# A change to a kernel

A Trainium2 kernel in Tile. Each change is traced through the code before it is run; then its result is given, and at the end why.

## The inputs

From the reference program:

~~~python
kernel_name = 'mk_sandwich_d2_jaxref_r8_67a172'
~~~

The reference program's inputs, by name, type and shape:

~~~text
L0_attn_x: float32 [16, 256, 128]
L0_attn_wq: float32 [128, 128]
L0_attn_wkv: float32 [256, 128]
L0_attn_wo: float32 [128, 128]
L0_attn_gamma: float32 [128]
L0_attn_beta: float32 [128]
L0_ffn_in_proj_w: float32 [384, 128]
L0_ffn_in_proj_b: float32 [384]
L0_ffn_out_w: float32 [128, 128]
L0_ffn_out_b: float32 [128]
L0_ffn_ln1_g: float32 [128]
L0_ffn_ln1_b: float32 [128]
L0_ffn_router_w: float32 [8, 128]
L0_ffn_router_b: float32 [8]
L0_ffn_w1: float32 [8, 128, 128]
L0_ffn_b1: float32 [8, 128]
L0_ffn_w2: float32 [8, 128, 128]
L0_ffn_b2: float32 [8, 128]
L0_ffn_ln2_g: float32 [128]
L0_ffn_ln2_b: float32 [128]
L1_attn_ln_g: float32 [128]
L1_attn_ln_b: float32 [128]
L1_attn_W_in: float32 [128, 256]
L1_attn_conv_w: float32 [128, 1, 4]
L1_attn_conv_b: float32 [128]
L1_attn_dt_w: float32 [128, 128]
L1_attn_dt_b: float32 [128]
L1_attn_B_w: float32 [128, 16]
L1_attn_C_w: float32 [128, 16]
L1_attn_log_A: float32 [128]
L1_attn_D_param: float32 [128]
L1_attn_W_out: float32 [128, 128]
L1_ffn_w1_w: float32 [512, 128]
L1_ffn_w1_s: float32 [512]
L1_ffn_w2_w: float32 [512, 128]
L1_ffn_w2_s: float32 [512]
L1_ffn_h1_w: float32 [512, 512]
L1_ffn_h1_s: float32 [512]
L1_ffn_h2_w: float32 [512, 512]
L1_ffn_h2_s: float32 [512]
L1_ffn_w3_w: float32 [128, 512]
L1_ffn_w3_s: float32 [128]
~~~

## The kernel

This version passes the check below. Parts that the changes do not touch are left out, as marked.

~~~python
import math
from contextlib import ExitStack, contextmanager
import concourse.bass as bass
import concourse.tile as tile
from concourse import mybir
from concourse.masks import make_identity
from concourse._compat import with_exitstack
F32 = mybir.dt.float32
F32R = mybir.dt.float32r
I32 = mybir.dt.int32
BF16 = mybir.dt.bfloat16
AF = mybir.ActivationFunctionType
ALU = mybir.AluOpType
AX = mybir.AxisListType
PSUM = bass.MemoryType.PSUM
P = 128
NS = 16
# ... lines 18 to 20 left out
NE = 8
DS = 16
KC = 4
G = 4
NG = NS // G
GN = G * P
EPS = 1e-5
BIG = 1e30
BK = 32
def bc(ap, dims):
    return bass.AP(ap.tensor, ap.offset, [list(ap.ap[0])] + [list(d) for d in dims])
@with_exitstack
def sandwich_kernel(ctx: ExitStack, tc: tile.TileContext, I: dict, out: bass.AP):
    nc = tc.nc
    V, S, PL, PE = nc.vector, nc.scalar, nc.gpsimd, nc.tensor
    x = I["x"]
    const = ctx.enter_context(tc.tile_pool(name="const", bufs=1))
    w_pool = [None]
    small = ctx.enter_context(tc.tile_pool(name="small", bufs=4))
    ps_mm = ctx.enter_context(tc.tile_pool(name="ps_mm", bufs=5, space=PSUM))
    ps_sc = ctx.enter_context(tc.tile_pool(name="ps_sc", bufs=2, space=PSUM))
    ps_x = ctx.enter_context(tc.tile_pool(name="ps_x", bufs=1, space=PSUM))
    def mm_tile():
        return ps_mm.tile([P, GN], F32, tag="mm", name="mm")
# ... lines 45 to 51 left out
    X = const.tile([P, 2, NS, P], F32, name="X")
# ... lines 53 to 57 left out
    ident = const.tile([P, P], F32, name="ident")
# ... lines 59 to 61 left out
    def load(name, shape=None, src=None, q=None, pool=None):
        pool = pool or w_pool[0]
        src = I[name] if src is None else src
        t = pool.tile(list(shape or src.shape), F32, name="c_" + name)
        (q or nc.sync).dma_start(out=t, in_=src)
        return t
    def load_row(name):
        n = I[name].shape[0]
        return load(name, [P, n], I[name].partition_broadcast(P))
    def load_col(name):
        return load(name, [P, 1], I[name].rearrange("(p o) -> p o", o=1))
    def pool(name, bufs=1, side="left", space=None):
        kw = {} if space is None else {"space": space}
        return tc.tile_pool(name=name, bufs=bufs, side=side, reuse_waits="tile", **kw)
    def weave(jobs, every=1, newest_first=False):
        jobs, active, t = list(jobs), [], 0
        while jobs or active:
            if jobs and t % every == 0:
                active.append(jobs.pop(0))
            for g in active[::-1] if newest_first else list(active):
                try:
                    next(g)
                except StopIteration:
                    active.remove(g)
            t += 1
            yield
    def run(jobs, done):
        jobs = list(jobs)
        while jobs:
            for job in list(jobs):
                name, before, g = job
                if done.issuperset(before):
                    mark = next(g, 0)
                    done.add(name if mark == 0 else mark)
                    if mark == 0:
                        jobs.remove(job)
    def keep(v, base, ch, pattern):
        PL.affine_select(
            out=v, in_=v, compare_op=ALU.is_ge, fill=0.0, base=base, pattern=pattern, channel_multiplier=ch
        )
    def row(t, n=G):
        return bc(t, [[0, n], [1, P]])
    def moments(st, n, rs=None):
        m, var, t, r = (small.tile([P, n], F32, tag=f"{x}{n}", name=f"{x}{n}") for x in ("mom", "var", "tmp", "rs"))
        rs = r if rs is None else rs
        V.tensor_tensor(t, st[:, :, 1], st[:, :, 4], ALU.subtract)
# ... lines 108 to 112 left out
        PL.tensor_scalar(rs, var, 1.0, EPS, ALU.mult, ALU.add)
        PL.tensor_tensor(rs, rs, mhalf[:, :n], ALU.pow)
        return m, var, rs
    def stats(src):
        n = len(src)
        st = small.tile([P, n, 6], F32, tag=f"st{n}", name="st")
        for i in range(n):
            V.bn_stats(st[:, i, :], src[i])
        if n > 4:
            return moments(st, n)
        mv = small.tile([P, n, 2], F32, tag=f"mv{n}", name="mv")
        for i in range(n):
            V.bn_aggr(mv[:, i, :], st[:, i, :])
        rs = small.tile([P, n], F32, tag=f"rs{n}", name="rs")
        PL.tensor_scalar(rs, mv[:, :, 1], 1.0, EPS, ALU.mult, ALU.add)
        PL.tensor_tensor(rs, rs, mhalf[:, :n], ALU.pow)
        return mv[:, :, 0], mv[:, :, 1], rs
    def apply_norm(dst, src, m, k, on_act=False):
        n = len(src)
        if on_act:
            nm = small.tile([P, n], F32, tag=f"nm{n}", name="nm")
            V.scalar_tensor_tensor(nm, m, -1.0, k, ALU.mult, ALU.mult)
        for i in range(n):
            if on_act:
                S.activation(dst[:, i, :], src[i], AF.Identity, bias=nm[:, i : i + 1], scale=k[:, i : i + 1])
            else:
                V.tensor_scalar(dst[:, i, :], src[i], m[:, i : i + 1], k[:, i : i + 1], ALU.subtract, ALU.mult)
    def blocks(t):
        return [t[:, i, :] for i in range(t.shape[1])]
    def norm(dst, src, on_act=False):
        m, _, rs = stats(blocks(src))
        apply_norm(dst, blocks(src), m, rs, on_act)
    def affine(t, g_row, b_row):
        PL.tensor_tensor(t, t, row(g_row), ALU.mult)
        PL.tensor_tensor(t, t, row(b_row), ALU.add)
    def transposed(src):
        ps = mm_tile()
        for i in range(G):
            PE.transpose(ps[:, i * P : (i + 1) * P], src[:, i, :], ident)
# ... lines 152 to 154 left out
    def flat(t):
        return t.rearrange("p g d -> p (g d)")
    def residual(c, g, y, src=None):
        xs = X[:, c, g * G : (g + 1) * G, :]
        norm(y, y if src is None else src, on_act=True)
        PL.tensor_tensor(xs, xs, y, ALU.add)
    def block_mask(pool, size):
        t = pool.tile([P, P // size], F32, name="of_block")
        PL.memset(t, 1.0)
        keep(t, 0, 1, [[-size, P // size]])
        keep(t, size - 1, -1, [[size, P // size]])
        return t
    def head_mask(pool):
        heads = pool.tile([P, 2, 8], F32, name="heads")
        PL.memset(heads, 1.0)
        keep(heads, 0, 1, [[-64, 2], [-HD, 8]])
        keep(heads, HD - 1, -1, [[64, 2], [HD, 8]])
        t = pool.tile([P, 8], F32, name="of_head")
        V.tensor_reduce(t, heads.rearrange("p r h -> p h r"), AX.X, ALU.max)
        return t
    def block_ident(pool):
        one = pool.tile([P, BK], F32, name="id32")
        V.tensor_reduce(one, ident.rearrange("p (r i) -> p i r", i=BK), AX.X, ALU.max)
        four = pool.tile([P, 4, BK], BF16, name="id4")
        V.tensor_copy(four, bc(one, [[0, 4], [1, BK]]))
        return one, four
    qk_scale = 1.0 / math.sqrt(HD)
# ... lines 182 to 187 stand in the diff
    TW = {"tw1T": (1, 4 * P), "tw2T": (1, 4 * P), "th1T": (4, 4 * P), "th2T": (4, 4 * P), "tw3T": (4, P)}
    def tern_src(n):
        return I[n].rearrange("(k p) o -> p k o", p=P)
    tmp = ExitStack()
    tmp_pool = tmp.enter_context(pool("tmp"))
    raw = tmp_pool.tile([P, 3 * GN + 8 * GN], F32, name="raw")
    o = 0
    for n, (k, w) in TW.items():
        for i in range(0, k, max(1, GN // w)):
            nc.sync.dma_start(
                out=raw[:, o : o + GN].rearrange("p (k o) -> p k o", o=w), in_=tern_src(n)[:, i : i + GN // w, :]
            )
            o += GN
    of_block = block_mask(const, BK)
    of_head = head_mask(const)
    id32, id4 = block_ident(const)
    early = const.tile([P, 1], F32, name="early")
    V.tensor_reduce(early, id32[:, 0:WIN], AX.X, ALU.max)
    oow_f = tmp_pool.tile([P, 4, QW], F32, name="oow_f")
    PL.memset(oow_f, 1.0)
    keep(oow_f, 0, 1, [[-BK, 4], [0, QW]])
    keep(oow_f, BK - 1, -1, [[BK, 4], [0, QW]])
    keep(oow_f, -1, -1, [[BK, 4], [1, QW]])
    keep(oow_f, WIN, 1, [[-BK, 4], [-1, QW]])
    oow1 = tmp_pool.tile([P, QW], F32, name="oow1")
    V.tensor_reduce(oow1, oow_f.rearrange("p r q -> p q r"), AX.X, ALU.max)
    oow = const.tile([P, QW], BF16, name="oow")
    V.tensor_scalar(oow, oow1, 1.0, BIG, ALU.subtract, ALU.mult)
    ahead = [None] * NG
    def first_stats(g):
        tiles = [X[:, c, g * G + i, :] for c in range(2) for i in range(G)]
        m, _, rs = stats(tiles)
        ahead[g] = [(m[:, c * G : (c + 1) * G], rs[:, c * G : (c + 1) * G]) for c in range(2)]
    for g in range(NG):
        first_stats(g)
    bits = const.tile([P, 1], I32, name="bits")
    any_bit = raw[:, 0:GN].bitcast(I32)
    for i in range(1, 11):
        V.tensor_tensor(any_bit, any_bit, raw[:, i * GN : (i + 1) * GN].bitcast(I32), ALU.bitwise_or)
    V.tensor_scalar(any_bit, any_bit, 0xFFF, None, ALU.bitwise_and)
    V.tensor_reduce(bits[:, 0:1], any_bit, AX.X, ALU.max)
    rest = const.tile([P, 2], F32, name="rest")
    V.tensor_copy(rest[:, 0:1], bits[:, 0:1])
    ps = mm_tile()
    PE.transpose(ps[0:1, :P], rest[:, 0:1], ident)
    V.tensor_reduce(rest[0:1, 1:2], ps[0:1, :P], AX.X, ALU.max)
    V.tensor_copy(bits[0:1, 0:1], rest[0:1, 1:2])
    tmp.close()
    with_rest = nc.values_load(bits[0:1, 0:1], min_val=0, max_val=0xFFF)
    def layers(exact):
        done = set()
        stacks = {n: ExitStack() for n in ("w", "a", "b", "h0", "m", "c", "d")}
        B_w = C_w = C_rep = W_in = W_out = conv_b = D_col = conv_w = dtB_w = dt_b = elsewhere = gamma = beta = half_of = inT = outT = in_b = ln_g = ln_b = m_in = m_out = m_same = mg = negA = s1 = s2 = sh1 = sh2 = s3 = same = same_block = x_b = None
        wc = stacks["w"].enter_context(pool("wc"))
        ag, ad = (stacks["a"].enter_context(pool(n, b)) for n, b in (("ag", 2), ("ad", 3)))
        bh0 = stacks["h0"].enter_context(pool("bh0", 1, "right"))
        ba = stacks["h0"].enter_context(pool("ba", 2, "right"))
        carry = ag.tile([P, NS // 2, 4, 2, HD], F32, name="carry", bufs=1)
        def scores(qe, kT, tau, s, r):
            rows = slice(r * 64, (r + 1) * 64)
            ps = sc_tile()[:, : 8 * QW].rearrange("p (h q) -> p h q", q=QW)
            PE.matmul(
                ps,
                lhsT=id4.rearrange("p j i -> p (j i)"),
                rhs=bc(oow, [[0, 8], [1, QW]]),
# ... lines 253 to 267 left out
            S.activation(tau[:, o : o + 8 * QW], ps.rearrange("p h q -> p (h q)"), AF.Sigmoid, scale=qk_scale)
# ... lines 269 to 280 left out
        def gather(ps, msgT, c, pair):
            m1 = ad.tile([P, 2, 4, 8, HD], F32, tag="m1", name="m1", bufs=2)
# ... lines 283 to 285 left out
            else:
                first = m1[:, 0, :, 0::4, :]
# ... lines 288 to 292 left out
        def front(c, g, u):
            n0 = g * G
# ... lines 295 to 297 left out
            m, rs = ahead[g][c]
# ... lines 299 to 357 left out
        def tail(c, g, u):
# ... lines 359 to 363 left out
            m, _, rs = stats(blocks(y))
# ... lines 365 to 368 left out
            m, _, rs = stats(blocks(y))
            yield
            apply_norm(y, blocks(y), m, rs, on_act=True)
            xs = X[:, c, g * G : (g + 1) * G, :]
            PL.tensor_tensor(xs, xs, y, ALU.add)
            yield
        def window_attention():
            index = [(c, g) for c in range(2) for g in range(NG)]
# ... lines 377 to 386 left out
            before = None
            for n in range(2 * len(units) + 1):
# ... lines 389 to 411 left out
                before = now
# ... lines 413 to 420 left out
        xb_h, xT_h = [], []
        def cross_tiles(pool):
            xb_h.append(pool.tile([P, NS, P], F32, name="xb"))
            xT_h.append(pool.tile([P, P, NS], F32, name="xTh"))
        cross_tiles(bh0)
        def cross_front(c, g):
            n0 = g * G
            xin = [X[:, c, n0 + i, :] for i in range(G)]
            m, _, rs = stats(xin)
# ... lines 430 to 474 left out
        def cross_scores(u, r):
            if r == 0:
                u["at"] = ba.tile([P, 2, 2, 8, BK], F32, tag="at", name="at")
# ... lines 478 to 509 left out
        def cross_values(u):
            at, ve = u["at"], u["ve"]
# ... lines 512 to 548 left out
        def cross_attention():
# ... lines 550 to 552 left out
            for n in range(16 + 2):
# ... lines 554 to 556 left out
                if n + 1 < 16:
                    if n == 7:
                        while not done.issuperset([("K", 1, g) for g in range(NG)]):
# ... lines 560 to 565 left out
                yield ("X", 0) if n == 9 else None
# ... lines 567 to 574 left out
        def constants():
            nonlocal B_w, C_w, C_rep, W_in, W_out, conv_b, D_col, conv_w, dtB_w, dt_b, elsewhere, gamma, beta, half_of, inT, outT, in_b, ln_g, ln_b, m_in, m_out, m_same, mg, negA, s1, s2, sh1, sh2, s3, same, same_block, x_b
            w_pool[0] = wc
            gamma, beta = load_row("gamma"), load_row("beta")
            inT, outT = load("inT"), load("outT")
            in_b = load("in_b", [P, 3], I["in_b"].rearrange("(k p) -> p k", p=P))
            x_b = load_row("out_b")
            ln_g, ln_b = load_col("ln_g"), load_col("ln_b")
            W_in = load("W_in")
            conv_w = load("conv_w")
            conv_b, D_col = load_col("conv_b"), load_col("D")
            dt_b = load_row("dt_b")
            dtB_w = wc.tile([P, P + DS], F32, name="dtB_w")
            nc.sync.dma_start(out=dtB_w[:, 0:P], in_=I["dt_w"])
            nc.sync.dma_start(out=dtB_w[:, P:], in_=I["B_w"])
            B_w, C_w = load("B_w"), load("C_w")
            W_out = load("W_out")
            s1, s2, sh1, sh2 = (load(n) for n in ("s1", "s2", "sh1", "sh2"))
            s3 = load_col("s3")
            negA = load_row("log_A")
            for _ in range(6):
                yield
            bv = ag.tile([P, P], F32, name="bv", bufs=1)
            V.tensor_copy(bv, bc(in_b[:, 2:3], [[0, P]]))
            ps = mm_tile()
# ... lines 600 to 602 left out
            V.tensor_copy(same_block, bc(of_block, [[1, 4], [0, HD]]))
            half_of = wc.tile([P, 2], F32, name="half_of")
            V.tensor_reduce(half_of, id32.rearrange("p (a b) -> p a b", b=NS), AX.X, ALU.max)
            elsewhere = wc.tile([P, 2, NS], BF16, name="elsewhere")
            V.tensor_scalar(elsewhere, bc(half_of, [[1, 2], [0, NS]]), 1.0, BIG, ALU.subtract, ALU.mult)
# ... lines 608 to 610 left out
            S.activation(negA, negA, AF.Exp)
            V.tensor_scalar(negA, negA, -1.0, None, ALU.mult)
            min_f = ag.tile([P, 4, P], F32, name="min_f", bufs=1)
            mout_f = ag.tile([P, 4 * 64 + P], F32, name="mout_f", bufs=1)
# ... lines 615 to 618 left out
            for i, h in enumerate(HALF):
                nb, w = P // (2 * h), 2 * h
                if h > 1:
                    v = min_f[:, i, :].rearrange("p (b x) -> p b x", x=w)
                    keep(v, -1, 1, [[-w, nb], [-1, w]])
                    keep(v, h - 1, -1, [[w, nb], [0, w]])
                v = mout_f[:, 64 * i : 64 * i + 64].rearrange("p (b y) -> p b y", y=h)
                keep(v, -h, 1, [[-w, nb], [0, h]])
                keep(v, h, -1, [[w, nb], [1, h]])
                v = mg[:, i, :].rearrange("p (b y) -> p b y", y=h)
                keep(v, 0, 1, [[-w, nb], [0, h]])
                keep(v, h - 1, -1, [[w, nb], [0, h]])
            v = min_f[:, 3, :].rearrange("p (n x) -> p n x", x=TS)
            keep(v, -1, 1, [[-TS, 8], [-1, TS]])
            keep(v, TS - 1, -1, [[TS, 8], [0, TS]])
            v = mout_f[:, 256:].rearrange("p (n x) -> p n x", x=TS)
            keep(v, 0, 1, [[-TS, 8], [0, TS]])
            keep(v, 0, -1, [[TS, 8], [1, TS]])
            same = wc.tile([P, 8], F32, name="same")
            PL.memset(same, 1.0)
            keep(same, 0, 1, [[-TS, 8]])
            keep(same, TS - 1, -1, [[TS, 8]])
            m_in = wc.tile([P, 4, P], F32R, name="m_in")
            m_out = wc.tile([P, 4 * 64 + P], F32R, name="m_out")
            m_same = wc.tile([P, 8, TS], F32R, name="m_same")
            V.tensor_copy(flat(m_in), flat(min_f))
            V.tensor_copy(m_out, mout_f)
            V.tensor_copy(m_same, bc(same, [[1, 8], [0, TS]]))
            C_rep = wc.tile([P, 8, DS], F32, name="C_rep")
            V.tensor_copy(C_rep, bc(C_w, [[0, 8], [1, DS]]))
            C_rep = flat(C_rep)
# ... lines 650 to 667 stand in the diff
            b2p = wm.tile([2 * NE, P], F32R, name="b2p")
            b2l = wm.tile([2 * NE, P], F32, name="b2l")
            is_hi = wm.tile([2 * NE, 2], F32, name="is_hi")
            PL.memset(is_hi, 1.0)
            keep(is_hi[:, 0:1], NE - 1, -1, [[0, 1]])
            V.tensor_scalar(is_hi[:, 1:2], is_hi[:, 0:1], -1.0, 1.0, ALU.mult, ALU.add)
            V.tensor_copy(b2p, b2)
# ... lines 675 to 692 stand in the diff
                    else:
# ... lines 694 to 725 stand in the diff
            of_e = [[1, NS], [0, NE]]
            V.tensor_tensor(
                pb, ps[:, : NS * NE].rearrange("p (i e) -> p i e", e=NE), bc(rout_b, [[0, NS], [1, NE]]), ALU.add
            )
            V.tensor_reduce(r1, pb, AX.X, ALU.max)
            V.tensor_tensor(pb, pb, bc(r1, of_e), ALU.subtract)
            S.activation(flat(pb), flat(pb), AF.Exp)
            yield
            V.tensor_reduce(r1, pb, AX.X, ALU.add)
            V.reciprocal(r1, r1)
            V.tensor_tensor(pb, pb, bc(r1, of_e), ALU.mult)
            for i in range(NS):
                V.max(v[:, i, :], pb[:, i, :])
            second = bc(v[:, 0, 1:2], [[8, NS], [0, NE]])
            V.tensor_tensor(gt, pb, second, ALU.is_gt)
            V.tensor_tensor(q, pb, second, ALU.is_equal)
            V.tensor_reduce(r1, gt, AX.X, ALU.add)
            V.tensor_tensor_scan(flat(cnt), flat(after_first), flat(q), 0.0, ALU.mult, ALU.add)
            V.tensor_tensor(cnt, cnt, bc(r1, of_e), ALU.add)
# ... lines 745 to 802 stand in the diff
        def third_part():
            nonlocal b2, bg, bd, x_tail, states, rs_h
            stacks["h0"].close()
            b2, bg, bd = (stacks["c"].enter_context(pool(n, b, "right")) for n, b in (("b2", 2), ("bg", 1), ("bd", 1)))
            x_tail = b2.tile([P, NS, KC - 1], F32, name="x_tail", bufs=1)
            states = b2.tile([P, 2, P], F32, name="states", bufs=1)
            rs_h = [b2.tile([P, NS], F32, name=f"rs_h{c}", bufs=1) for c in range(2)]
            PL.memset(x_tail, 0.0)
            yield
        def ssm_in(c, g):
            n0 = g * G
            if g % 2 == 0:
                for of, t in ((xs_q, "xs"), (sz_q, "sz")):
                    of[c, g // 2] = b2.tile([P, 8, P], F32, tag=t, name=t)
            xin = [X[:, c, n0 + i, :] for i in range(G)]
            m, var, rs = stats(xin)
            V.tensor_copy(rs_h[c][:, n0 : n0 + G], rs)
            k = small.tile([P, G], F32, tag="k4", name="k4")
            V.tensor_tensor(k, rs, rs, ALU.mult)
# ... lines 822 to 824 left out
            V.tensor_tensor(k, k, rs, ALU.mult)
            yield
            xl = bg.tile([P, G, P], F32, tag="xl", name="xl", bufs=1)
            apply_norm(xl, xin, m, k)
# ... lines 829 to 831 left out
            S.activation(flat(xT), ps, AF.Identity, bias=ln_b, scale=ln_g)
            yield
            xp = bg.tile([P, G, KC - 1 + P], F32, tag="xp", name="xp")
            ps = mm_tile()
            PE.matmul(ps, lhsT=W_in[:, 0:P], rhs=flat(xT), start=True, stop=True)
            PL.tensor_copy(xp[:, :, 0 : KC - 1], x_tail[:, n0 : n0 + G, :])
            S.copy(xp[:, :, KC - 1 :], ps.rearrange("p (g t) -> p g t", t=P))
            if c == 0:
                PL.tensor_copy(x_tail[:, n0 : n0 + G, :], xp[:, :, P : P + KC - 1])
            ps = mm_tile()
            PE.matmul(ps, lhsT=W_in[:, P : 2 * P], rhs=flat(xT), start=True, stop=True)
            th = bg.tile([P, GN], F32, tag="th", name="th")
            S.activation(th, ps, AF.Tanh)
            V.scalar_tensor_tensor(flat(sz_q[c, g // 2][:, n0 % 8 : n0 % 8 + G, :]), th, 1.0, ps, ALU.add, ALU.mult)
# ... lines 846 to 850 left out
            th = bg.tile([P, GN], F32, tag="th", name="th")
            S.activation(th, flat(cv), AF.Tanh)
# ... lines 853 to 863 left out
        def ssm_quad(c, quad, q):
            sz = sz_q[c, q][:, :, quad * 64 : quad * 64 + 64]
            xs = xs_q[c, q][:, quad * 4 : quad * 4 + 4, :]
            xs_k = flat(xs)
            pd = [sc_tile() for _ in range(2)]
            v = bd.tile([P, 2, 2, P], F32, tag="sp_v", name="sp_v")
            for i in range(4):
                o = pd[i // 2][:, (i % 2) * 144 : (i % 2) * 144 + 144]
                PE.matmul(o, lhsT=xs[:, i, :], rhs=dtB_w, start=True, stop=True)
                if i % 2:
                    V.tensor_tensor(
                        v[:, i // 2], bc(pd[i // 2], [[144, 2], [1, P]]), bc(dt_b, [[0, 2], [1, P]]), ALU.add
                    )
            v = v.rearrange("p a b d -> p (a b d)")
            Bm = bd.tile([P, 4, 8, DS], F32, tag="Bm", name="Bm", bufs=2)
            for i in range(2):
                V.tensor_tensor(
                    Bm[:, 2 * i : 2 * i + 2, :, :],
                    bc(pd[i][:, P:], [[144, 2], [0, 8], [1, DS]]),
                    bc(same, [[0, 2], [1, 8], [0, DS]]),
                    ALU.mult,
                )
            ps = mm_tile()
            PE.matmul(ps[0:DS, :], lhsT=B_w, rhs=xs_k, start=True, stop=True)
            BT = bd.tile([DS, 4, P], F32, tag="BT", name="BT")
            S.copy(flat(BT), ps[0:DS, :])
            ps = mm_tile()
            PE.matmul(ps, lhsT=C_rep, rhs=xs_k, start=True, stop=True)
            CT = bd.tile([DS, 4, P], F32, tag="CT", name="CT")
            S.copy(flat(CT), ps[0:DS, :])
            Cm = bd.tile([P, 4, P], F32, tag="Cm", name="Cm", bufs=2)
            V.tensor_tensor(
                Cm.rearrange("p k (n t) -> p k n t", t=TS),
                ps.rearrange("p (k n t) -> p k n t", n=8, t=TS),
                bc(same, [[0, 4], [1, 8], [0, TS]]),
# ... lines 899 to 951 left out
            E = bd.tile([P, 4, 384], F32, tag="E", name="E")
# ... lines 953 to 969 left out
            first = c == 0 and quad == 0
# ... lines 971 to 1009 left out
        def ssm_out(c, g):
            n0 = g * G
# ... lines 1012 to 1021 left out
            m, _, rs = stats(blocks(y))
            yield
            apply_norm(y, blocks(y), m, rs, on_act=True)
            xs = X[:, c, n0 : n0 + G, :]
            PL.tensor_tensor(xs, xs, y, ALU.add)
            yield
        d1 = None
        def fourth_part():
            nonlocal d1
            stacks["m"].close()
            d1 = stacks["d"].enter_context(pool("d1"))
            yield
        def ffn(c, g):
            n0 = g * G
            xin = [X[:, c, n0 + i, :] for i in range(G)]
            m, _, rs = stats(xin)
            yield
            xn = g_tile(d1, "xn")
            apply_norm(xn, xin, m, rs)
            yield
            ps = transposed(xn)
            if exact:
                xh, xl = (d1.tile([P, GN], F32R, tag=t, name=t) for t in ("xh", "xl"))
                S.copy(xh, ps)
                V.tensor_tensor(xl, ps, xh.bitcast(F32), ALU.subtract)
                parts = [[xh, xl]]
            else:
                xT = g_tile(d1, "xT")
                S.copy(flat(xT), ps)
                parts = [[flat(xT)]]
            yield
            def product(ps, w, o, parts):
                n = len(parts) * len(parts[0])
                i = 0
                for k, xs in enumerate(parts):
                    for xp in xs:
                        PE.matmul(ps, lhsT=w[:, k, o * P : (o + 1) * P], rhs=xp, start=(i == 0), stop=(i == n - 1))
                        i += 1
            def layer(tag, bufs, unit, parts):
                if exact:
                    hi, lo = (d1.tile([P, 4, GN], F32R, tag=tag + t, name=tag + t, bufs=bufs) for t in "hl")
                    for o in range(4):
                        f = d1.tile([P, GN], F32, tag="f", name="f", bufs=2)
                        unit(o, f, parts)
                        if o % 2:
                            V.tensor_copy(hi[:, o, :], f)
                            PL.tensor_tensor(lo[:, o, :], f, hi[:, o, :].bitcast(F32), ALU.subtract)
                        else:
                            S.copy(hi[:, o, :], f)
                            V.tensor_tensor(lo[:, o, :], f, hi[:, o, :].bitcast(F32), ALU.subtract)
                    return [[hi[:, k, :], lo[:, k, :]] for k in range(4)]
                f = d1.tile([P, 4, GN], F32, tag=tag + "h", name=tag, bufs=bufs)
# ... lines 1074 to 1076 left out
            def gate(o, f, parts):
                pa, pb = mm_tile(), mm_tile()
                product(pa, tw["tw1T"], o, parts)
                product(pb, tw["tw2T"], o, parts)
                a = d1.tile([P, GN], F32, tag="a", name="a")
                S.activation(a, pa, AF.Tanh, scale=s1[:, o : o + 1])
                V.scalar_tensor_tensor(a, a, 1.0, pa, ALU.add, ALU.mult)
                V.scalar_tensor_tensor(f, pb, s2[:, o : o + 1], a, ALU.mult, ALU.mult)
            def hidden(wn, sc):
                def unit(o, f, parts):
                    ps = mm_tile()
                    product(ps, tw[wn], o, parts)
                    S.activation(f, ps, AF.Gelu, scale=sc[:, o : o + 1])
# ... lines 1090 to 1092 left out
            yield ("F2", c, g)
# ... lines 1094 to 1100 left out
            ps = mm_tile()
            product(ps, tw["tw3T"], 0, parts)
            yT = g_tile(d1, "xT")
            S.activation(flat(yT), ps, AF.Identity, scale=s3)
            yield
            ps = transposed(yT)
            po = blocks(ps.rearrange("p (j c) -> p j c", c=P))
            m, _, rs = stats(po)
            yield
            y = g_tile(d1, "y")
            apply_norm(y, po, m, rs, on_act=True)
            xs = X[:, c, n0 : n0 + G, :]
            PL.tensor_tensor(xs, xs, y, ALU.add)
            nc.sync.dma_start(
                out=out[n0 : n0 + G, c * P : (c + 1) * P, :].rearrange("n t d -> t n d"),
                in_=X[:, c, n0 : n0 + G, :],
            )
            yield
        groups = [(c, g) for c in range(2) for g in range(NG)]
        quads = [("Q", c, q, i) for c in range(2) for q in range(2) for i in range(2)]
        jobs = [("W", (), window_attention()), ("C", (), constants())]
# ... lines 1122 to 1142 stand in the diff
    with tc.If(with_rest < 1) as is_exact:
        layers(True)
    with is_exact.Else():
        layers(False)
def _arrays(d):
    import numpy as np
    f = lambda name: np.asarray(d[name])
    wkv = f("L0_attn_wkv").reshape(NH, 2, HD, P)
    a, b, s, t = "L0_attn_", "L0_ffn_", "L1_attn_", "L1_ffn_"
    got = {
        "x": f(a + "x"),
        "wqT": f(a + "wq").T,
        "wkT": wkv[:, 0].reshape(P, P).T,
        "wvT": wkv[:, 1].reshape(P, P).T,
        "woT": f(a + "wo").T,
        "gamma": f(a + "gamma"),
        "beta": f(a + "beta"),
        "inT": f(b + "in_proj_w").T,
        "in_b": f(b + "in_proj_b"),
        "outT": f(b + "out_w").T,
        "out_b": f(b + "out_b"),
        "ln1_g": f(b + "ln1_g"),
        "ln1_b": f(b + "ln1_b"),
        "ln2_g": f(b + "ln2_g"),
# ... lines 1167 to 1175 stand in the diff
        "W_in": f(s + "W_in"),
        "conv_w": f(s + "conv_w").reshape(P, KC),
        "conv_b": f(s + "conv_b"),
        "dt_w": f(s + "dt_w"),
        "dt_b": f(s + "dt_b"),
        "B_w": f(s + "B_w"),
        "C_w": f(s + "C_w"),
        "log_A": f(s + "log_A"),
        "D": f(s + "D_param"),
        "W_out": f(s + "W_out"),
        "tw1T": f(t + "w1_w").T,
        "tw2T": f(t + "w2_w").T,
        "th1T": f(t + "h1_w").T,
        "th2T": f(t + "h2_w").T,
        "tw3T": f(t + "w3_w").T,
        "s1": f(t + "w1_s").reshape(4, P).T,
        "s2": f(t + "w2_s").reshape(4, P).T,
        "sh1": f(t + "h1_s").reshape(4, P).T,
        "sh2": f(t + "h2_s").reshape(4, P).T,
        "s3": f(t + "w3_s"),
    }
    return {k: np.ascontiguousarray(v) for k, v in got.items()}
def kernel(**inputs):
    import concourse.bacc as bacc
    from concourse.bass_utils import run_bass_kernel_spmd
# ... lines 1201 to 1205 left out
    out = nc.dram_tensor("out_0", (NS, 2 * P, P), F32, kind="ExternalOutput").ap()
# ... lines 1207 to 1210 left out
~~~

## The check

Each version is built for the chip and then run in the instruction-level simulator with its race detector on. The run must end, and the outputs must be finite and agree with the reference within bounds. A version can fail by a data race, a semaphore race, a deadlock, NaN or inf, wrong values, a read of memory that it has not written, or a refusal by the build. The simulator fills memory that was never written with NaN and refuses most reads of bytes that still belong to an earlier tile. Tile gives a tile its slot at its first write; tiles of one tag take their slots in the order in which the code first writes them, while other ready work may be reordered; a deadlock over slots is found when the kernel is built.

## Change 1, to the kernel above

~~~diff
--- before.py
+++ after.py
@@ -182,6 +182,7 @@
     QW = BK + WIN
     QS = P + WIN
     TS = 16
+    NT = NS + NE - 2
     HALF = (8, 4, 2, 1)
     w_pool[0] = const
     wqT, wkT, wvT, woT = (load(n, q=nc.scalar) for n in ("wqT", "wkT", "wvT", "woT"))
@@ -650,18 +651,16 @@
             yield
         def second_part():
             nonlocal tw_pool, wm, bh1, bm
-            nonlocal routT, rout_b, ln1_g, ln1_b, ln2_g, ln2_b, w1T, w2T, b1T, b2p, of_expert, after_first
+            nonlocal routT, rout_b, ln1_g, ln1_b, ln2_g, ln2_b, b1, b2p, after_first, after_first_n, earlier, ones, iota, row_f, h_dram, o_dram
             stacks["a"].close()
             tw_pool = stacks["b"].enter_context(pool("tw"))
             wm, bh1, bm = (stacks["m"].enter_context(pool(n, b)) for n, b in (("wm", 1), ("bh1", 1), ("bm", 2)))
             cross_tiles(bh1)
             w_pool[0] = wm
             routT, rout_b = load("routT"), load_row("rout_b")
-            ln1_g, ln1_b = load_col("ln1_g"), load_col("ln1_b")
+            ln1_g, ln1_b = load_row("ln1_g"), load_row("ln1_b")
             ln2_g, ln2_b = load_row("ln2_g"), load_row("ln2_b")
-            w1T = load("w1T", [P, NE, P], I["w1T"].rearrange("e i o -> i e o"), nc.gpsimd)
-            w2T = load("w2T", [P, NE, P], I["w2T"].rearrange("e i o -> i e o"), nc.gpsimd)
-            b1T = load("b1T")
+            b1 = load("b1")
             b2 = wm.tile([2 * NE, P], F32, name="b2")
             for i in range(2):
                 nc.gpsimd.dma_start(out=b2[i * NE : (i + 1) * NE, :], in_=I["b2"])
@@ -675,18 +674,41 @@
             V.tensor_tensor(b2l, b2, b2p.bitcast(F32), ALU.subtract)
             V.tensor_scalar(b2l, b2l, is_hi[:, 1:2], None, ALU.mult)
             V.scalar_tensor_tensor(b2p, b2p.bitcast(F32), is_hi[:, 0:1], b2l, ALU.mult, ALU.add)
-            of_expert = wm.tile([NE, NE, P], BF16, name="of_expert")
-            V.tensor_copy(of_expert, bc(ident[0:NE, 0:NE], [[1, NE], [0, P]]))
             after_first = wm.tile([P, NS, NE], F32, name="after_first")
             PL.memset(after_first, 1.0)
             PL.memset(after_first[:, :, 0:1], 0.0)
+            after_first_n = wm.tile([P, NE, NS], F32, name="after_first_n")
+            PL.memset(after_first_n, 1.0)
+            PL.memset(after_first_n[:, :, 0:1], 0.0)
+            earlier_f = wm.tile([P, P], F32, name="earlier_f")
+            PL.memset(earlier_f, 1.0)
+            keep(earlier_f, -1, -1, [[1, P]])
+            earlier = wm.tile([P, P], BF16, name="earlier")
+            V.tensor_copy(earlier, earlier_f)
+            ones = wm.tile([P, P], BF16, name="ones")
+            V.memset(ones, 1.0)
+            iota_i = wm.tile([P, P], I32, name="iota_i")
+            PL.iota(iota_i, [[1, P]], base=0, channel_multiplier=0)
+            iota = wm.tile([P, P], BF16, name="iota")
+            V.tensor_copy(iota, iota_i)
+            of_row = wm.tile([P, 1], I32, name="of_row")
+            PL.iota(of_row, [[0, 1]], base=0, channel_multiplier=1)
+            row_f = wm.tile([P, 2], F32, name="row_f")
+            V.tensor_copy(row_f[:, 0:1], of_row)
+            V.tensor_scalar(of_row, of_row, NE - 1, None, ALU.bitwise_and)
+            V.tensor_copy(row_f[:, 1:2], of_row)
+            h_dram, o_dram = (
+                [stacks["m"].enter_context(tc.tile_pool(name=f"{n}{c}", bufs=1, space=bass.MemoryType.DRAM)).tile(
+                    [k * P, P], F32, name=f"{n}{c}") for c in range(2)]
+                for n, k in (("hd", NS), ("od", NT))
+            )
             yield
         def ternary():
             for n, (k, o) in TW.items():
                 w = tw[n] = tw_pool.tile([P, k, o], F32R if exact else F32, name="w_" + n)
                 for i in range(k):
                     if exact:
-                        t = bm.tile([P, 4 * P], F32, tag="raw", name="raw")[:, :o]
+                        t = bm.tile([P, 4 * P], F32, tag="hs", name="raw", bufs=3)[:, :o]
                         nc.sync.dma_start(out=t, in_=tern_src(n)[:, i, :])
                         yield
                         PL.tensor_copy(w[:, i, :], t)
@@ -694,32 +716,36 @@
                         nc.sync.dma_start(out=w[:, i, :], in_=tern_src(n)[:, i, :])
         tw_pool = wm = bh1 = bm = None
         tw = {}
-        routT = rout_b = ln1_g = ln1_b = ln2_g = ln2_b = w1T = w2T = b1T = b2p = of_expert = after_first = None
-        hT_h, mask_h = {}, {}
-        def before_experts(c, g):
+        routT = rout_b = ln1_g = ln1_b = ln2_g = ln2_b = b1 = b2p = after_first = after_first_n = None
+        earlier = ones = iota = row_f = h_dram = o_dram = None
+        slot_h, from_h, of_h, b1_h, hot_h = {}, {}, {}, {}, {}
+        def h_rows(c, g):
+            return h_dram[c][g * GN : (g + 1) * GN, :].rearrange("(n p) d -> p n d", p=P)
+        def before_experts(c, g, logits):
             n0 = g * G
             ps = mm_tile()
             for i in range(G):
                 PE.matmul(ps[:, i * P : (i + 1) * P], lhsT=xT_h[c][:, :, n0 + i], rhs=outT, start=True, stop=True)
-            h = bm.tile([P, G, P], F32, tag="h", name="h")
-            V.tensor_tensor(h, ps.rearrange("p (n d) -> p n d", d=P), xb_h[c][:, n0 : n0 + G, :], ALU.add)
+            h = xb_h[c][:, n0 : n0 + G, :]
+            V.tensor_tensor(h, ps.rearrange("p (n d) -> p n d", d=P), h, ALU.add)
             m, _, rs = stats(blocks(h))
             yield
-            apply_norm(h, blocks(h), m, rs)
+            for i in range(G):
+                V.scalar_tensor_tensor(h[:, i, :], h[:, i, :], m[:, i : i + 1], ln1_g, ALU.subtract, ALU.mult)
+                V.scalar_tensor_tensor(h[:, i, :], h[:, i, :], rs[:, i : i + 1], ln1_b, ALU.mult, ALU.add)
+            nc.sync.dma_start(out=h_rows(c, g), in_=h)
             yield
             ps = transposed(h)
-            hT = hT_h[c, g] = bm.tile([P, GN], F32, tag="hT", name="hT", bufs=NG + 1)
-            S.activation(hT, ps, AF.Identity, bias=ln1_b, scale=ln1_g)
+            hT = bm.tile([P, GN], F32, tag="hsT", name="hT", bufs=2)
+            S.copy(hT, ps)
+            for i in range(G):
+                o = (n0 + i) * NE
+                PE.matmul(logits[:, o : o + NE], lhsT=hT[:, i * P : (i + 1) * P], rhs=routT, start=True, stop=True)
         def route(c):
-            yield from weave([before_experts(c, g) for g in range(NG)])
-            ps = mm_tile()
-            for i in range(NS):
-                PE.matmul(
-                    ps[:, i * NE : (i + 1) * NE], lhsT=hT_h[c, i // G][:, i % G * P : (i % G + 1) * P], rhs=routT,
-                    start=True, stop=True,
-                )
+            ps = ps_x.tile([P, GN], F32, tag="acc", name="logits")
+            yield from weave([before_experts(c, g, ps) for g in range(NG)])
             pb, q, gt, sel, cnt, v = (
-                small.tile([P, NS, NE], F32, tag="r_" + n, name="r_" + n, bufs=1)
+                bm.tile([P, NS, NE], F32, tag="r_" + n, name="r_" + n, bufs=1)
                 for n in ("pb", "q", "gt", "sel", "cnt", "v")
             )
             r1 = small.tile([P, NS], F32, tag="r1", name="r1")
@@ -745,58 +771,150 @@
             V.scalar_tensor_tensor(sel, cnt, 2.0, q, ALU.is_le, ALU.mult)
             V.tensor_tensor(sel, sel, gt, ALU.add)
             V.tensor_tensor_scan(flat(cnt), flat(after_first), flat(sel), 0.0, ALU.mult, ALU.add)
-            mask = mask_h[c] = small.tile([P, NS, 2, NE], F32, tag="mask", name="mask", bufs=1)
-            for k in range(2):
-                V.scalar_tensor_tensor(mask[:, :, k, :], cnt, 2.0, sel, ALU.is_equal, ALU.mult)
-            yield
-        def experts(c, g):
+            mask = bm.tile([P, NS, NE], BF16, tag="mask", name="mask", bufs=1)
+            V.scalar_tensor_tensor(mask, cnt, 2.0, sel, ALU.is_equal, ALU.mult)
+            yield
+            mask_e = mask.rearrange("p n e -> p e n")
+            ps = mm_tile()
+            PE.matmul(ps[:, 0:P], lhsT=earlier, rhs=mask_e, start=True, stop=True)
+            PE.matmul(ps[:, P : 2 * P], lhsT=ones, rhs=mask_e, start=True, stop=True)
+            upto, all_n = (ps[:, i * P : (i + 1) * P] for i in range(2))
+            at = bm.tile([P, NE, NS], F32, tag="r_at", name="r_at", bufs=1)
+            V.tensor_tensor_scan(flat(at), flat(after_first_n), all_n, 0.0, ALU.mult, ALU.add)
+            ti = bm.tile([P, NE], I32, tag="r_ti", name="r_ti", bufs=1)
+            V.tensor_scalar(ti, bc(at[:, 0, NS - 1 :], [[NS, NE]]), P - 1.0, None, ALU.add)
+            V.tensor_scalar(ti, ti, 7, None, ALU.logical_shift_right)
+            te = bm.tile([P, 2, NE], F32, tag="r_te", name="r_te", bufs=1)
+            V.tensor_copy(te[:, 0, :], ti)
+            V.tensor_tensor_scan(te[:, 1, :], bc(after_first[:, 0, 1:2], [[0, NE]]), te[:, 0, :], 0.0, ALU.mult, ALU.add)
+            V.tensor_tensor(flat(at), flat(at), all_n, ALU.subtract)
+            V.tensor_tensor(flat(at), flat(at), upto, ALU.add)
+            V.tensor_tensor(te[:, 0, :], te[:, 1, :], te[:, 0, :], ALU.subtract)
+            V.scalar_tensor_tensor(at, bc(te[:, 0, :], [[1, NE], [0, NS]]), float(P), at, ALU.mult, ALU.add)
+            V.tensor_tensor(at, at, mask_e, ALU.mult)
+            V.tensor_reduce(r1, at.rearrange("p e n -> p n e"), AX.X, ALU.add)
+            slot = slot_h[c] = small.tile([P, NS], I32, tag="slot", name="slot", bufs=2)
+            V.tensor_copy(slot, r1)
+            ge = bm.tile([P, NT, NE], F32, tag="r_ge", name="r_ge", bufs=1)
+            V.tensor_tensor(ge, bc(iota, [[1, NT], [0, NE]]), bc(te[:, 1, :], [[0, NT], [1, NE]]), ALU.is_ge)
+            et = bm.tile([P, NT], F32, tag="r_et", name="r_et", bufs=1)
+            V.tensor_reduce(et, ge, AX.X, ALU.add)
+            V.tensor_scalar(et, et, NE - 1.0, None, ALU.min)
+            of = of_h[c] = small.tile([1, NT], I32, tag="of", name="of", bufs=2)
+            V.tensor_copy(of, et[0:1, :])
+            hot = hot_h[c] = small.tile([2 * NE, NT], F32R, tag="hot", name="hot", bufs=2)
+            V.tensor_scalar(hot, et[: 2 * NE, :], row_f[: 2 * NE, 1:2], None, ALU.is_equal)
+            yield
+            lh = bm.tile([P, 2, NS], I32, tag="r_lh", name="r_lh", bufs=1)
+            V.tensor_scalar(lh[:, 0, :], slot, P - 1, None, ALU.bitwise_and)
+            V.tensor_scalar(lh[:, 1, :], slot, 7, None, ALU.logical_shift_right)
+            lhb = bm.tile([P, 2, NS], BF16, tag="r_lhb", name="r_lhb", bufs=1)
+            V.tensor_copy(lhb, lh)
+            place = bm.tile([P, NS, P], BF16, tag="place", name="place", bufs=1)
+            V.tensor_tensor(place, bc(iota, [[0, NS], [1, P]]), bc(lhb[:, 0, :], [[1, NS], [0, P]]), ALU.is_equal)
+            number = bm.tile([P, 2, NS, NT], BF16, tag="number", name="number", bufs=1)
+            in_tile = number[:, 0]
+            V.tensor_tensor(in_tile, bc(iota, [[0, NS], [1, NT]]), bc(lhb[:, 1, :], [[1, NS], [0, NT]]), ALU.is_equal)
+            V.tensor_tensor(number[:, 1], in_tile, bc(iota, [[1, NS], [0, NT]]), ALU.mult)
+            V.tensor_scalar(in_tile, in_tile, row_f[:, 0:1], None, ALU.mult)
+            ps = mm_tile()
+            PE.matmul(ps[:, P : P + NT], lhsT=b1, rhs=hot[:NE, :].bitcast(F32), start=True, stop=True)
+            bias = b1_h[c] = small.tile([P, NT], F32, tag="b1", name="b1", bufs=2)
+            V.tensor_copy(bias, ps[:, P : P + NT])
+            ps = mm_tile()
+            po = ps[:, : 2 * NT].rearrange("p (k t) -> p k t", t=NT)
+            for i in range(NS):
+                PE.matmul(po, lhsT=place[:, i, :], rhs=number[:, 0:2, i, :], start=(i == 0), stop=(i == NS - 1))
+            low = bm.tile([P, NT], F32, tag="r_low", name="r_low", bufs=1)
+            V.tensor_copy(low, po[:, 0, :])
+            fr = from_h[c] = small.tile([P, NT], I32, tag="from", name="from", bufs=2)
+            V.scalar_tensor_tensor(fr, po[:, 1, :], float(P), low, ALU.mult, ALU.add)
+            yield
+        def rows_of(index):
+            return bass.IndirectOffsetOnAxis(ap=index, axis=0)
+        def experts(c):
+            def fetch(k):
+                tiles = range(4 * k, min(4 * k + 4, NT))
+                hs = bm.tile([P, G, P], F32, tag="hs", name="hs", bufs=3)
+                ws = []
+                for j, t in enumerate(tiles):
+                    e = nc.sync.value_load(of_h[c][0:1, t : t + 1], min_val=0, max_val=NE - 1)
+                    w = bm.tile([P, 2, P], F32, tag="wt", name="wt", bufs=8)
+                    nc.sync.dma_start(out=w, in_=I["w12"][bass.ds(e, 1)].rearrange("a i k o -> i (a k) o"))
+                    ws.append(w)
+                    PL.indirect_dma_start(
+                        out=hs[:, j, :], out_offset=None, in_=h_dram[c], in_offset=rows_of(from_h[c][:, t : t + 1])
+                    )
+                return hs, ws
+            def first(hs, ws, k):
+                n = len(ws)
+                ps = mm_tile()
+                for j in range(n):
+                    PE.transpose(ps[:, j * P : (j + 1) * P], hs[:, j, :], ident)
+                hT = bm.tile([P, GN], F32, tag="hsT", name="hsT", bufs=2)
+                S.copy(hT[:, : n * P], ps[:, : n * P])
+                yield
+                ps = mm_tile()
+                he = bm.tile([P, G, P], F32, tag="he", name="he", bufs=2)
+                for j in range(n):
+                    PE.matmul(
+                        ps[:, j * P : (j + 1) * P], lhsT=ws[j][:, 0, :], rhs=hT[:, j * P : (j + 1) * P],
+                        start=True, stop=True,
+                    )
+                    b = b1_h[c][:, 4 * k + j : 4 * k + j + 1]
+                    S.activation(he[:, j, :], ps[:, j * P : (j + 1) * P], AF.Gelu, bias=b)
+                yield
+                ps = mm_tile()
+                for j in range(n):
+                    o, t = ps[:, j * P : (j + 1) * P], 4 * k + j
+                    PE.matmul(o, lhsT=he[:, j, :], rhs=ws[j][:, 1, :], start=True, stop=False)
+                    PE.matmul(o, lhsT=bc(hot_h[c][:, t : t + 1], [[0, P]]), rhs=b2p, start=False, stop=True)
+                oe = bm.tile([P, G, P], F32, tag="oe", name="oe", bufs=2)
+                S.copy(flat(oe)[:, : n * P], ps[:, : n * P])
+                nc.sync.dma_start(
+                    out=o_dram[c][4 * k * P : (4 * k + n) * P, :].rearrange("(n p) d -> p n d", p=P), in_=oe[:, :n, :]
+                )
+                yield
+            n = (NT + 3) // 4
+            fetched = [fetch(0), fetch(1)]
+            yield
+            active = []
+            for k in range(n):
+                if k + 2 < n:
+                    fetched.append(fetch(k + 2))
+                active.append(first(*fetched[k], k))
+                for _ in range(2):
+                    for a in list(active):
+                        if next(a, 0) == 0:
+                            active.remove(a)
+                    yield
+            while active:
+                for a in list(active):
+                    if next(a, 0) == 0:
+                        active.remove(a)
+                yield
+        def after_experts(c, g):
             n0 = g * G
-            hT = hT_h[c, g]
-            ps = mm_tile()
+            h = bm.tile([P, G, P], F32, tag="h", name="h")
+            nc.sync.dma_start(out=h, in_=h_rows(c, g))
+            og = bm.tile([P, G, P], F32, tag="og", name="og")
             for i in range(G):
-                PE.transpose(
-                    ps[: 2 * NE, i * P : (i + 1) * P], mask_h[c][:, n0 + i].rearrange("p k e -> p (k e)"), ident
+                PL.indirect_dma_start(
+                    out=og[:, i, :], out_offset=None, in_=o_dram[c],
+                    in_offset=rows_of(slot_h[c][:, n0 + i : n0 + i + 1]),
                 )
-            mT = bm.tile([2 * NE, GN], F32R, tag="mT", name="mT")
-            S.copy(mT, ps[: 2 * NE, :])
-            off = bm.tile([NE, GN], BF16, tag="off", name="off")
-            V.tensor_scalar(off, ps[:NE, :], 1.0, BIG, ALU.subtract, ALU.mult)
-            yield
-            acc = ps_x.tile([P, GN], F32, tag="acc", name="acc")
-            before = []
-            for r in range(NE // 2 + 1):
-                hes = []
-                for e in range(2 * r, 2 * r + 2) if r < NE // 2 else ():
-                    ps = mm_tile()
-                    PE.matmul(ps, lhsT=w1T[:, e, :], rhs=hT, start=True, stop=False)
-                    PE.matmul(ps, lhsT=of_expert[:, e, :], rhs=off, start=False, stop=True)
-                    he = bm.tile([P, GN], F32, tag="he", name="he", bufs=4)
-                    S.activation(he, ps, AF.Gelu, bias=b1T[:, e : e + 1])
-                    hes.append((e, he))
-                if r == 1:
-                    PE.matmul(acc, lhsT=b2p, rhs=mT, start=True, stop=False)
-                for e, he in before:
-                    PE.matmul(acc, lhsT=w2T[:, e, :], rhs=he, start=False, stop=(e == NE - 1))
-                before = hes
-                if r < NE // 2:
-                    yield ("E3", c, g) if r == NE // 2 - 1 else None
-            V.tensor_tensor(hT, hT, acc, ALU.add)
-            yield
-            ps = mm_tile()
-            for i in range(G):
-                PE.transpose(ps[:, i * P : (i + 1) * P], hT[:, i * P : (i + 1) * P], ident)
-            y = bm.tile([P, G, P], F32, tag="h", name="y")
-            po = blocks(ps.rearrange("p (n d) -> p n d", d=P))
-            m, _, rs = stats(po)
-            yield
-            apply_norm(y, po, m, rs)
-            affine(y, ln2_g, ln2_b)
-            yield
-            m, _, rs = stats(blocks(y))
-            yield
-            apply_norm(y, blocks(y), m, rs, on_act=True)
+            yield
+            V.tensor_tensor(og, og, h, ALU.add)
+            m, _, rs = stats(blocks(og))
+            yield
+            apply_norm(og, blocks(og), m, rs)
+            affine(og, ln2_g, ln2_b)
+            yield
+            m, _, rs = stats(blocks(og))
+            yield
+            apply_norm(og, blocks(og), m, rs, on_act=True)
             xs = X[:, c, n0 : n0 + G, :]
-            PL.tensor_tensor(xs, xs, y, ALU.add)
+            PL.tensor_tensor(xs, xs, og, ALU.add)
             yield
         b2 = bg = bd = x_tail = states = rs_h = None
         xs_q, sz_q = {}, {}
@@ -1122,21 +1240,21 @@
         jobs += [(("K", c, g), [("A", c, g)] + ["2"] * c, cross_front(c, g)) for c, g in groups]
         jobs += [("2", ["W", "C"], second_part()), ("X", [("K", 0, g) for g in range(NG)], cross_attention()), ("T", ["2"], ternary())]
         jobs += [(("R", 0), ["2", ("X", 0)], route(0)), (("R", 1), ["X", ("R", 0)], route(1))]
-        for n, (c, g) in enumerate(groups):
-            before = [("E3",) + groups[n - 1]] if n else []
-            jobs.append((("E", c, g), [("R", c)] + before, experts(c, g)))
+        for c in range(2):
+            jobs.append((("S", c), [("R", c)], experts(c)))
+            jobs += [(("E", c, g), [("S", c)], after_experts(c, g)) for g in range(NG)]
         jobs.append(("3", ["X", ("R", 0)], third_part()))
         for c, g in groups:
-            before = [("O", 0, g // 2 * 2 + i) for i in range(2)] if c else []
-            jobs.append((("I", c, g), ["3", ("E", c, g)] + before, ssm_in(c, g)))
+            needs = [("O", 0, g // 2 * 2 + i) for i in range(2)] if c else []
+            jobs.append((("I", c, g), ["3", ("E", c, g)] + needs, ssm_in(c, g)))
         for n, (_, c, q, i) in enumerate(quads):
-            before = [("Q3",) + quads[n - 1][1:]] if n else []
-            jobs.append((quads[n], [("I", c, 2 * q), ("I", c, 2 * q + 1)] + before, ssm_quad(c, i, q)))
+            needs = [("Q3",) + quads[n - 1][1:]] if n else []
+            jobs.append((quads[n], [("I", c, 2 * q), ("I", c, 2 * q + 1)] + needs, ssm_quad(c, i, q)))
         jobs += [(("O", c, g), [("Q", c, g // 2, 1)], ssm_out(c, g)) for c, g in groups]
         jobs.append(("4", ["T"] + [("E", 1, g) for g in range(NG)], fourth_part()))
         for n, (c, g) in enumerate(groups):
-            before = [("F2",) + groups[n - 1]] if n else []
-            jobs.append((("F", c, g), ["4", ("O", c, g)] + before, ffn(c, g)))
+            needs = [("F2",) + groups[n - 1]] if n else []
+            jobs.append((("F", c, g), ["4", ("O", c, g)] + needs, ffn(c, g)))
         run(jobs, done)
         for n in ("d", "b", "w", "c"):
             stacks[n].close()
@@ -1167,9 +1285,8 @@
         "ln2_b": f(b + "ln2_b"),
         "routT": f(b + "router_w").T,
         "rout_b": f(b + "router_b"),
-        "w1T": f(b + "w1").transpose(0, 2, 1),
-        "w2T": f(b + "w2").transpose(0, 2, 1),
-        "b1T": f(b + "b1").T,
+        "w12": np.stack([f(b + "w1").transpose(0, 2, 1), f(b + "w2").transpose(0, 2, 1)], axis=2),
+        "b1": f(b + "b1"),
         "b2": f(b + "b2"),
         "ln_g": f(s + "ln_g"),
         "ln_b": f(s + "ln_b"),
~~~

### Trace

**1. Hunks in order.**
- `NT = NS + NE - 2` = 22.
- `second_part`: `w1T`, `w2T`, `b1T` and `of_expert` go. `b1`, `after_first_n`, `earlier`, `ones`, `iota`, `row_f` and DRAM tiles `h_dram` [2048,128] and `o_dram` [2816,128] per c arrive. `ln1_*` become rows.
- `ternary`: the raw tile moves to `bm` tag `hs`, bufs 3.
- `before_experts`: h lives in `xb_h[c]`, is stored to `h_dram`, and logits go to the `ps_x` tag `acc`.
- `route`: computes slots, a tile-to-expert map, inverse rows and bias columns.
- `experts(c)`: 22 tiles of 128 rows with tags `hs` 3, `wt` 8, `hsT` 2, `he` 2, `oe` 2.
- `after_experts(c, g)`: tags `h` and `og`, with no bufs argument.
- Jobs: `("S", c)` is added, the `E` jobs lose their chain, and `before` is renamed `needs`.
- `_arrays`: `w12` is [8,128,2,128] and `b1` is [8,128].

**2. Is 22 tiles enough?** The mask is `cnt == 2` times `sel`, so each token has one expert, the second selected by index. Expert 0 can never be second. With 7 experts and 2048 = 16·128 rows, the sum of ceilings is at most 16+7-1 = 22. NT holds.

**3. Slot arithmetic.** `earlier` keeps -1 - p + m >= 0, so it counts partitions below m. The scan over `flat(at)` restarts at n = 0 because `after_first_n[:, :, 0:1]` is 0. Subtracting `all_n` makes it exclusive, and adding `upto` gives the rank. `ti` = (count+127)>>7, and `te[:,1]` is the inclusive tile sum. `te[:,0]` becomes the first tile. For expert 0, te1 = 0, so tile 0 has `ge` true at least once and the count names expert 1 when that expert has rows. Unused tiles count 8 and `ALU.min` with 7 bounds them. The largest slot is 2815, exact in fp32.

**4. Inverse map.** `place` is one-hot in slot & 127, and `number` holds p and i in the column slot >> 7. All values are at most 127, exact in bf16. The matmul yields p and i, and `fr` = 128·i + p, which matches `"(n p) d -> p n d"`. Padding rows give 0, a row that exists. `low` is copied to SBUF first, so the last Vector instruction has only one PSUM tensor input, as the Trainium skill's PSUM page requires.

**5. Are all new bytes written before a read?** `fetch(5)` covers tiles 20 and 21, and `first` uses n = 2 there: `hT[:, : n * P]`, `oe[:, :n, :]`. Writes to `o_dram` are rows 0..2047 for k = 0..3, 2048..2559 for k = 4, and 2560..2815 for k = 5. Nothing is left unwritten. `row_f` has both columns filled, column 1 being p & 7, so `hot` selects row e of b2p and row e+8 (high and low). `b1` is [8,128] against `hot[:NE]`, giving [128,22].

**6. PSUM groups.** In `first`, each o has start=True, stop=False, then start=False, stop=True, before the next j opens its group in that bank. The PSUM page says a first matmul clears bits over the bank, not data, so finished neighbours survive. Logits groups are single matmuls at disjoint columns. These close.

**7. LN1.** (h-m)·g, then ·rs + b, with rows along d: equal to the old transposed affine. h overwrites `xb_h[c]`, and its DMA read is traced before R0 ends, hence before `third_part` closes `h0`. Lines that use `xb_h` in the cross part are left out. The residual now adds `og` and `h`, the same sum as before.

**8. Does the lookahead in `experts` lock?** `fetch(0)` and `fetch(1)` take 8 `wt` slots and 2 `hs`. `fetch(2)` is traced before `first(0)`. Its ninth `wt` waits for w0, whose readers need only `hs` 0, an mm tile, `hsT`, and `he`. None of these is a later tile of `wt` or `hs`, and other ready work may go ahead. A raw tile of `ternary` between them is freed by its own copy. For k = 3 the same holds one trip later. No cycle.

**9. Does `after_experts` lock?** `bm` is opened with bufs 2, so `og` and `h` have two slots each. The jobs are `(("E", c, g), [("S", c)], after_experts(c, g))` for g = 0..3. The old `[("E3",) + groups[n - 1]]` is gone. In `run`, S adds its name and the four E jobs stand later in the same list, so all four start in one pass and then move one yield each per pass.

Trace order by pass:
- pass 1: h0/og0, h1/og1, h2/og2, h3/og3 are fetched
- pass 2: `V.tensor_tensor(og, og, h, ALU.add)` and the first stats of g = 0, 1, 2, 3
- pass 3: `apply_norm`, `affine`
- pass 4: the second stats of g = 0, 1, 2, 3
- pass 5: norm and `PL.tensor_tensor(xs, xs, og, ALU.add)`

The third `og` needs the slot of og0 or og1. Each is last read in pass 5 of its own job.

**10. Can og0 reach pass 5 without og2?** Pass 5 of g = 0 needs its second stats. `stats` with n = 4 makes `st4`, `mv4` and `rs4` tiles in `small`. In the tag `st4` the code's order is S1(0), S1(1), S1(2), S1(3), S2(0), and so on. S1(2) is first written by `V.bn_stats(st[:, i, :], src[i])` on og2. Tiles of one tag are first written in code order, so S2(0) may not be written before S1(2). The chain is:
- S1(2) waits for og2
- og2 waits for the slot of og0 or og1
- og0 waits for S2(0), and og1 for S2(1)
- both stand behind S1(2) in `st4`

That is a cycle. Four `small` buffers do not open it, since the block is the order, not the number. Reordering other work does not help either, as every link is data, slot or tag order.

**11. Could another job's timing stagger the four?** Nothing printed does: their prerequisites are identical, and `run` takes each once per pass. Old `before_experts` used `weave`, which starts one job per step and has one stats per h, so its shape is different. `h` itself does not cycle: h0 is freed in pass 2, by an add traced before the one that reads h2.

**12. Remaining places.** `mask_e` is a [P,8,16] operand against a flat 128-column output: equal counts, and the Trainium skill does not say that shapes must match. Registers from `value_load` stay small in number per fetch. Each DRAM tile is read under the name it was written by.

**13. Weighing.** The arithmetic holds. The fault expected is the cycle of `og` (two slots) with `st4` order among four simultaneous `after_experts` jobs, present on every schedule that keeps tag order, and met when the kernel is built. The forecast is a deadlock. What remains uncertain is the left-out lines and how the builder treats the order within a tag.

Verdict before the run: it deadlocks (chance of passing: 24 in 100).

### Result

The version deadlocked.

~~~text
DeadlockException: Deadlock detected!
Tile xp_5904 (needed by I-5907, InstTensorCopy from kernel.py::955) is waiting for a slot of tag 'xp' (without tag= or offset=, a tile's tag is its name) of pool 'bg' (bufs=1); all of that tag's slots are held by xp_5888.
Tile og_5154 (needed by I-5157, InstDMACopy from kernel.py::902) is waiting for a slot of tag 'og' (without tag= or offset=, a tile's tag is its name) of pool 'bm' (bufs=2); all of that tag's slots are held by og_5124, og_5139.
Tile h_6559 (needed by I-6560, InstDMACopy from kernel.py::899) is waiting for a slot of tag 'h' (without tag= or offset=, a tile's tag is its name) of pool 'bm' (bufs=2); all of that tag's slots are held by h_5152, h_5167.
Tile wt_5688 (needed by I-5689, InstDMACopy from kernel.py::843) is waiting for a slot of tag 'wt' (without tag= or offset=, a tile's tag is its name) of pool 'bm' (bufs=8); all of that tag's slots are held by wt_5445, wt_5459, wt_5473, wt_5487, wt_5530, wt_5544, wt_5558, wt_5572.
Tile hs_5986 (needed by I-6000, InstDMACopy from kernel.py::845) is waiting for a slot of tag 'hs' (without tag= or offset=, a tile's tag is its name) of pool 'bm' (bufs=3); all of that tag's slots are held by hs_5520, hs_5678, hs_5812.
If the tiles on a line above must be live at the same time, raise bufs= for their tag or give some of them another tag.
  line 1324, in kernel: with tile.TileContext(nc) as tc:
~~~

## Trying a fix

Steps 9 and 10 found it: og_5154, the third `og`, waits while og_5124 and og_5139 hold both slots of `bm`, closing the cycle through the tag `st4`. A repair must let one group take its second statistics before a later group's first; chaining the `after_experts` jobs does so without more space.

~~~diff
--- before.py
+++ after.py
@@ -1243,5 +1243,7 @@
         for c in range(2):
             jobs.append((("S", c), [("R", c)], experts(c)))
-            jobs += [(("E", c, g), [("S", c)], after_experts(c, g)) for g in range(NG)]
+            for g in range(NG):
+                needs = [("E",) + groups[c * NG + g - 1]] if c or g else []
+                jobs.append((("E", c, g), [("S", c)] + needs, after_experts(c, g)))
         jobs.append(("3", ["X", ("R", 0)], third_part()))
         for c, g in groups:
~~~

Each `after_experts` job now starts only when the previous one is traced to its end, so at most one `og` and one `h` are live in code order, and `st4` order can no longer close the cycle. The `ssm_in` jobs start apart again. The `xp`, `wt` and `hs` lines look like followers of the blocked groups, but left-out lines could hide a cycle of their own, and wrong values or register use were never reached. Space is unchanged. Chance of passing: 72 in 100.

The patched version passed the check.

The run confirms that chaining the jobs removes the deadlock; the patched version was not run on a chip. The patch cures the fault for the check but adds more order than needed: two `og` slots allow two groups to be interleaved in code order, and the chain gives that up. The chain orders only the tracing of the jobs, so a later group's ready work may still be moved ahead. "A repair must let one group take its second statistics" is too strong, since four `og` slots would also open the cycle if space allowed. The pass supports reading the other waits as followers.

## Why change 1 failed

The deciding rule is the stated check's: tiles of one tag are first written in the order of the code. An order over `st4` can therefore hold back the release of an `og` slot, although other ready work may be reordered.

Before the change, the `E3` prerequisite kept the groups apart, and the first statistics of a group read PSUM before its `y` was first written, so they waited for no slot of the tag `h`. The change dropped that prerequisite and left `og` at the pool's two slots.

On a chip. The build stops while the instructions are being ordered, so no program exists and nothing reaches a chip.

The trace in hindsight. The forecast of a deadlock was right. Steps 9 and 10 decided it, and they hold; step 11 rightly cleared the `h` tiles of the four jobs.

Step 8's "No cycle" fits the pass, because the patched version keeps the lookahead in `experts` as it was. The arithmetic of steps 2 to 5 and the shapes of step 12 also stand in the patched version, whose outputs agreed with the reference. Step 7 rested partly on left-out `xb_h` lines, and the pass shows no fault there.

To carry over. When a change drops the prerequisite that staggered sibling jobs, count how many start in the same pass against the bufs of each tile they hold across yields. Then check whether its release needs a later tile of another shared tag that a waiting sibling must first-write earlier.
